# A change to a kernel

A Trainium2 kernel in raw Bass. Each change is traced through the code before it is run; then its result is given, and at the end why.

## The inputs

From the reference program:

~~~python
kernel_name = 'mk_adj_resnorm_d4_adj_r2_8dc669'
~~~

The reference program's inputs, by name, type and shape:

~~~text
x: float32 [32, 256, 256]
adj: float32 [32, 256, 256]
nodemask: bool [32, 256]
L0_gnn_W: float32 [256, 512]
L1_gnn_W1: float32 [256, 256]
L1_gnn_b1: float32 [256]
L1_gnn_W2: float32 [256, 256]
L1_gnn_b2: float32 [256]
L1_gnn_W3: float32 [256, 256]
L1_gnn_b3: float32 [256]
L2_gnn_W_qkv: float32 [256, 1536]
L2_gnn_W_out: float32 [512, 256]
L2_gnn_b_out: float32 [256]
L3_gnn_W_qk: float32 [128, 256]
L3_gnn_W_v: float32 [256, 256]
~~~

## The kernel

This version passes the check below. Parts that the changes do not touch are left out, as marked.

~~~python
from contextlib import ExitStack
import numpy as np
import concourse.bass as bass
from concourse import mybir
F32 = mybir.dt.float32
F32R = mybir.dt.float32r
ALU = mybir.AluOpType
ACT = mybir.ActivationFunctionType
AX = mybir.AxisListType
def graph_blocks_kernel(nc, x_d, adj_d, nodemask, xT_d, adjT_d, w0_d, w123_d, L1_b1, L1_b2, L1_b3, wqkv_d, wout_d,
                        L2_bout, w3_d, out):
    G, N, F = out.shape
    P = 128
    NT = N // P
    FT = F // P
    D = 64
    HEADS = wout_d.shape[0] * wout_d.shape[1] // D
    PAIRS = HEADS // 2
# ... lines 19 to 21 left out
    ADJS = 4
    QK_SCALE = D ** -0.5
    BIG = 2.0 ** 100
# ... lines 25 to 29 left out
    with ctx:
        def sb(name, shape, dt=F32):
            return ctx.enter_context(nc.sbuf_tensor(name, shape, dt))
        def sem(name):
            return ctx.enter_context(nc.semaphore(name))
# ... lines 35 to 44 left out
        one = sb("one", [1, 1])
# ... lines 46 to 50 left out
        wout = [sb(f"wout_{s}", [P, PAIRS, F], F32R) for s in "hl"]
# ... lines 52 to 68 left out
        adjT = [sb(f"adjT_{s}", [P, ADJS, NT, N], F32R) for s in "hl"]
# ... lines 70 to 91 left out
        oT = [sb(f"oT_{s}", [P, PAIRS, N], F32R) for s in "hl"]
        x3_pre = sb("x3_pre", [P, NT, F])
        x3 = sb("x3", [P, NT, F])
        x3T = [sb(f"x3T_{s}", [P, FT, N], F32R) for s in "hl"]
# ... lines 96 to 99 left out
        minus_gate = sb("minus_gate", [P, NT])
# ... lines 101 to 108 stand in the diff
        wout_raw = y_sb.rearrange("p b t f -> p (b t) f")
        early_sup, early_hidT = ([o[:, 2 * i:2 * i + 2] for o in oT] for i in range(2))
# ... lines 111 to 116 left out
        def hidT_of(g):
            return early_hidT if g == 1 else hidT
        last_qkv3 = xT_sb.rearrange("p b k n -> p b (k n)")[:, :, 0:L3C]
        def x3_of(g):
            return x1 if g == G - 1 else x3
        def qkv3_of(g):
            return last_qkv3 if g == G - 1 else qkv3
# ... lines 124 to 137 left out
        Y = 4
# ... lines 139 to 146 stand in the diff
        HID = (1, 5)
# ... lines 148 to 150 left out
        PV = (6, 7, 1, 0)
        MASK = 0
        def bank(n):
# ... lines 154 to 159 stand in the diff
        (dma_mask, dma_w3, dma_wqkv, dma_wout, dma_biases) = (
# ... lines 161 to 166 stand in the diff
        act_x3, act_y, act_last_qk = sem("act_x3"), sem("act_y"), sem("act_last_qk")
        (pe_mask, pe_w0, pe_w3, pe_xT, pe_adjT, pe_sup0, pe_self, pe_agg, pe_gcn, pe_x2T, pe_v,
         pe_qk, pe_scores, pe_probT, pe_pv, pe_y, pe_x3T, pe_proj3, pe_adjk, pe_gate_row, pe_gate_col) = (
            sem(n) for n in ("pe_mask", "pe_w0", "pe_w3", "pe_xT", "pe_adjT", "pe_sup0", "pe_self", "pe_agg",
# ... lines 171 to 173 left out
        (act_w, act_mask, act_mask_fp, act_xT, act_adjT, act_deg, act_exp_adj, act_minus_big, act_sup0, act_self,
         act_x1_hi, act_x2T, act_v, act_qk, act_exp, act_probT, act_oT, act_x3T, act_qkv3, act_gate_exp,
         act_gate_col) = (
            sem(n) for n in ("act_w", "act_mask", "act_mask_fp", "act_xT", "act_adjT", "act_deg", "act_exp_adj",
# ... lines 178 to 181 left out
        (dve_w, dve_xT, dve_adjT, dve_deg, dve_rdeg, dve_adj_sum, dve_extra, dve_sup0, dve_agg, dve_x1_pre,
         dve_x1_b3, dve_x1_lo, dve_x2_pre, dve_x2_bout, dve_x2T, dve_qk, dve_scores, dve_rsum, dve_prob, dve_oT,
         dve_x3_pre, dve_x3T, dve_k3_hi, dve_k3, dve_gate,
         dve_gate_shift, dve_gate_rsum, dve_gate_prob, dve_x4_pre) = (
            sem(n) for n in ("dve_w", "dve_xT", "dve_adjT", "dve_deg", "dve_rdeg", "dve_adj_sum", "dve_extra",
# ... lines 187 to 192 left out
        dve_last_y = sem("dve_last_y")
        def once(g):
            return min(g + 1, G)
        def nth(g, p):
            return min(PAIRS * g + p + 1, PAIRS * G)
        def nth2(g, p, i):
            return min(2 * (PAIRS * g + p) + i + 1, 2 * PAIRS * G)
        def live(g):
# ... lines 201 to 206 stand in the diff
            return bank(GATE_COL_LATE if g == G - 2 else GATE_COL)
# ... lines 208 to 216 left out
        def reuse(eng, semaphore, n):
            if n > 0:
                eng.wait_ge(semaphore, n)
# ... lines 220 to 225 stand in the diff
        def _(sp):
            def fetch(dst, src, g, semaphore):
                sp.dma_start(dst[:, g % 2], src[bass.ds(g, 1)].rearrange("g p n f -> (g p) n f")) \
# ... lines 229 to 243 left out
            def load(g):
# ... lines 245 to 247 left out
                reuse(sp, dve_adj_sum, once(g - 2))
                reuse(sp, act_deg, once(g - 2))
                reuse(sp, dve_extra, once(g - 2))
# ... lines 251 to 256 stand in the diff
                    .then_inc(dma_out[(G - 1) % 2], 16)
# ... lines 258 to 262 left out
            sp.dma_start(mask_all_u8[:, :], nodemask).then_inc(dma_mask, 16)
            load_x(0)
            def load_w0(half):
                sp.dma_start(w0_raw[:, :, (1 - half) * F:(2 - half) * F], w0_d[half]).then_inc(dma_w0[half], 16)
            def load_w123(i):
                sp.dma_start(w123_raw[:, i], w123_d[i]).then_inc(dma_w123[i], 16)
# ... lines 269 to 288 left out
            sp.dma_start(wqkv_raw[:, :, :], wqkv_d).then_inc(dma_wqkv, 16)
# ... lines 290 to 297 stand in the diff
            store_last(1)
            for b in range(2):
                sp.wait_ge(dma_out[b], 16 * (G // 2 + b))
# ... lines 301 to 358 left out
        def _(act):
            def copy(dst, src, scale=1.0):
                return nc.scalar.activation(dst, src, ACT.Copy, scale=scale)
# ... lines 362 to 397 left out
            def degrees(g):
                if not live(g):
                    return
                act.wait_ge(dma_adj[g % 2], loaded(g))
                reuse(act, dve_rdeg, once(g - 1))
                for t in range(NT):
                    last = nc.scalar.activation(adj_junk[:, t], adj_sb[:, g % 2, t], ACT.Copy,
                                                accum_out=deg[:, t:t + 1])
                last.then_inc(act_deg, 1)
            def adj_exp(g):
                if not live(g):
                    return
                act.wait_ge(dma_adj[g % 2], loaded(g))
                reuse(act, dve_extra, once(g - 1))
                nc.scalar.activation(exp_adj[:, :, :], adj_sb[:, g % 2], ACT.Exp, scale=-1.0) \
                    .then_inc(act_exp_adj, 1)
            def mask_bias(g):
# ... lines 415 to 419 left out
                for t in range(NT):
                    last = nc.scalar.activation(minus_big[:, g % 2, t], mask_row[:, g % 2], ACT.Copy,
                                                bias=-BIG, scale=big_col[:, t, g:g + 1])
# ... lines 423 to 450 left out
            def hidden(layer, g):
# ... lines 452 to 456 left out
                for h in range(FT):
                    last = nc.scalar.activation(hid_of(g)[:, h], bank(HID[layer])[:, h * N:(h + 1) * N], ACT.Relu,
                                                bias=(b1_col, b2_col)[layer][:, h:h + 1])
# ... lines 460 to 470 left out
            def values(g):
                if not live(g):
                    return
                act.wait_ge(pe_v, once(g))
                copy(v_sb[:, :, :], bank2(VALUES), scale=MIX).then_inc(act_v, 1)
# ... lines 476 to 482 left out
            def exps(g, p, i):
                if not live(g):
                    return
                act.wait_ge(dve_scores, nth2(g, p, i))
                for h in range(2):
                    last = nc.scalar.activation(prob[:, p % 2, i, h], prob[:, p % 2, i, h], ACT.Exp,
                                                bias=shift[:, p % 2, h, i:i + 1], scale=-1.0,
                                                accum_out=psum_exp[:, p % 2, h, i:i + 1])
                last.then_inc(act_exp, 1)
            def probs_t(g, p, h):
                if not live(g):
                    return
                act.wait_ge(pe_probT, nth2(g, p, h))
                copy(probT[:, p % 2, h], halves(bank(PROBT[p][h]))).then_inc(act_probT, 1)
            def out_hi(g, p):
                if not live(g):
                    return
                act.wait_ge(pe_pv, nth(g, p))
                copy(oT[0][:, p], bank(PV[p])[:, 0:N]).then_inc(act_oT, 1)
            def x3_hi(g):
# ... lines 503 to 509 stand in the diff
                act.wait_ge(pe_proj3, once(g))
                if g == G - 1:
                    copy(qkv3_of(g)[:, :, 0:2 * D], bank2(PROJ3)[:, :, 0:2 * D]).then_inc(act_last_qk, 1)
                    copy(qkv3_of(g)[:, :, 2 * D:L3C], bank2(PROJ3)[:, :, 2 * D:L3C]).then_inc(act_qkv3, 1)
                else:
                    copy(qkv3_of(g)[:, :, :], bank2(PROJ3)[:, :, 0:L3C]).then_inc(act_qkv3, 1)
            def gate_exps(g):
# ... lines 517 to 528 stand in the diff
                    return
# ... lines 530 to 535 left out
                for t in range(NT):
                    last = nc.scalar.activation(dst[:, t], src[:, t], ACT.Identity,
                                                bias=centre[:, k - 2, t:t + 1], scale=rstd[:, k, t:t + 1])
                last.then_inc(act_y if k == 3 else act_x3, 1)
            def slot(s):
# ... lines 541 to 547 left out
                x_hi(s)
# ... lines 549 to 558 stand in the diff
                adj_exp(s)
# ... lines 560 to 562 left out
                norm_apply(3, s - 5)
                sup_hi(2, s - 1)
                sup0_hi(s)
# ... lines 566 to 572 stand in the diff
                probs_t(s - 2, 1, 1)
                x2_hi(s - 1)
                norm_apply(2, s - 3)
# ... lines 576 to 587 left out
            def first_graphs():
# ... lines 589 to 602 left out
                self_copy(1)
# ... lines 604 to 613 stand in the diff
                degrees(2)
# ... lines 615 to 709 left out
                hidden_hi(0, 3)
# ... lines 711 to 723 stand in the diff
                adj_exp(4)
                sup_hi(2, 3)
                mask_bias(3)
# ... lines 727 to 733 stand in the diff
                probs_t(2, 1, 0)
                probs_t(2, 1, 1)
                norm_apply(2, 1)
# ... lines 737 to 748 left out
            def last_graphs():
# ... lines 750 to 758 left out
                out_hi(G - 2, 3)
# ... lines 760 to 765 stand in the diff
                probs_t(G - 1, 0, 1)
                probs_t(G - 1, 1, 0)
# ... lines 768 to 776 stand in the diff
# ... lines 777 to 779 left out
# ... lines 780 to 785 stand in the diff
                tail_qkv(G - 1)
                gate_exps(G - 2)
                gate_column(G - 2)
# ... lines 789 to 797 left out
        def _(dve):
            V_ = nc.vector
            def f32(ap):
                return ap.bitcast(F32)
            def lo(dst, src, hi_part):
                return V_.tensor_tensor(dst, src, f32(hi_part), ALU.subtract)
# ... lines 804 to 816 left out
            def w123_lo(i):
                weight_lo(w123[1][:, i], w123_raw[:, i], w123[0][:, i], W1 + i)
            def wout_lo():
                weight_lo(wout[1][:, :, :], wout_raw[:, :, :], wout[0][:, :, :], W_OUT)
# ... lines 821 to 826 left out
            def norm_stats(k, g):
                if not live(g):
                    return
                if k == 0:
                    dve.wait_ge(dve_x1_pre, once(g))
                if k == 1:
                    dve.wait_ge(dve_x2_pre, once(g))
                if k == 2:
                    dve.wait_ge(dve_x3_pre, once(g))
                if k == 3:
                    dve.wait_ge(dve_x4_pre, once(g))
                norm_sums(k, g, (x1_pre, x2_pre, x3_pre, x4_of(g))[k])
            def norm_mean(k, g):
                if not live(g):
                    return
                dve.wait_ge(dve_bn[k], once(g))
                for t in range(NT):
                    last = V_.bn_aggr(out=mv[:, place_of(k, g), t], in_=bn[:, place_of(k, g), t])
                last.then_inc(dve_mv[k], 1)
            def norm_apply(k, g):
# ... lines 847 to 872 left out
            def degrees(g):
                if not live(g):
                    return
                dve.wait_ge(act_deg, once(g))
                V_.tensor_scalar(rdeg[:, :], deg[:, :], DEG_EPS, None, ALU.max).then_inc(dve_deg, 1)
                dve.wait_ge(dve_deg, once(g))
                V_.reciprocal(rdeg[:, :], rdeg[:, :]).then_inc(dve_rdeg, 1)
            def adj_sum(g):
                if not live(g):
                    return
                dve.wait_ge(act_exp_adj, once(g))
                V_.tensor_tensor(exp_adj[:, :, :], exp_adj[:, :, :], adj_sb[:, g % 2], ALU.add) \
                    .then_inc(dve_adj_sum, 1)
# ... lines 886 to 898 left out
            def sup0_lo(g):
                if not live(g):
                    return
                dve.wait_ge(act_sup0, once(g))
                lo(sup_of(g)[1][:, :, :], halves(bank(SUP0)), sup_of(g)[0][:, :, :]).then_inc(dve_sup0, 1)
            def aggregate(g):
                if not live(g):
                    return
                dve.wait_ge(pe_agg, once(g))
                dve.wait_ge(act_self, once(g))
                dve.wait_ge(dve_rdeg, once(g))
                for t in range(NT):
                    last = V_.scalar_tensor_tensor(out=x1_pre[:, t], in0=bank(AGG)[:, t * F:(t + 1) * F],
                                                   scalar=rdeg[:, t:t + 1], in1=self_part[:, t],
                                                   op0=ALU.mult, op1=ALU.add)
                last.then_inc(dve_agg, 1)
# ... lines 915 to 923 left out
            def x1_bias(g):
                if not live(g):
                    return
                if g == 0:
                    dve.wait_ge(dma_biases, 16 * BIAS_DMAS)
                bias_sum(x1_b3[:, :, :], x1[:, :, :], b3_row).then_inc(dve_x1_b3, 1)
# ... lines 930 to 933 left out
            def x1_lo(g):
                if not live(g):
                    return
                dve.wait_ge(act_x1_hi, once(g))
                lo(fT_of(g)[1][:, :, :], x1[:, :, :], fT_of(g)[0][:, :, :]).then_inc(dve_x1_lo, 1)
            def sup_lo(layer, g):
                if not live(g):
                    return
                dve.wait_ge(act_sup[layer], once(g))
                lo(sup_of(g)[1][:, :, :], halves(bank(SUP[layer])), sup_of(g)[0][:, :, :]).then_inc(dve_sup[layer], 1)
            def hidden_lo(layer, g):
                if not live(g):
                    return
                dve.wait_ge(act_hid_hi[layer], once(g))
                lo(hidT_of(g)[1][:, :, :], hid_of(g)[:, :, :], hidT_of(g)[0][:, :, :]).then_inc(dve_hid[layer], 1)
# ... lines 949 to 964 left out
            def scores(g, p, i):
                if not live(g):
                    return
                dve.wait_ge(pe_scores, nth(g, p))
                dve.wait_ge(act_minus_big, once(g))
                for h in range(2):
                    last = V_.tensor_tensor_reduce(
                        out=prob[:, p % 2, i, h], in0=bank(SCORES[p] + h)[:, i * N:(i + 1) * N],
                        in1=minus_big[:, g % 2, i], scale=-QK_SCALE, scalar=3.0e38, op0=ALU.add, op1=ALU.min,
                        accum_out=shift[:, p % 2, h, i:i + 1])
                last.then_inc(dve_scores, 1)
            def recip_sums(g, p):
                if not live(g):
                    return
                dve.wait_ge(act_exp, nth2(g, p, 1))
                dve.wait_ge(act_exp, nth2(g, p, 0))
                V_.reciprocal(rsum[:, p % 2], psum_exp[:, p % 2]).then_inc(dve_rsum, 1)
            def probs(g, p, h):
                if not live(g):
                    return
                if h == 0:
                    dve.wait_ge(dve_rsum, nth(g, p))
                for i in range(NT):
                    last = V_.scalar_tensor_tensor(out=prob[:, p % 2, i, h], in0=prob[:, p % 2, i, h],
                                                   scalar=rsum[:, p % 2, h, i:i + 1], in1=extra[:, g % 2, i],
                                                   op0=ALU.mult, op1=ALU.add)
                last.then_inc(dve_prob, 1)
            def out_lo(g, p):
                if not live(g):
                    return
                dve.wait_ge(act_oT, nth(g, p))
                lo(oT[1][:, p], bank(PV[p])[:, 0:N], oT[0][:, p]).then_inc(dve_oT, 1)
            def attention_out(g):
                if not live(g):
                    return
                dve.wait_ge(pe_y, once(g))
                x3_done(dve, g - 1)
                dve.wait_ge(dve_x2_bout, once(g))
                V_.tensor_tensor(x3_pre[:, :, :], halves(bank(Y)), x2_bout[:, g % 2], ALU.add) \
                    .then_inc(dve_x3_pre, 1)
            def x3_lo(g):
# ... lines 1006 to 1012 stand in the diff
                if g == G - 1:
                    dve.wait_ge(act_last_qk, 1)
                else:
                    dve.wait_ge(act_qkv3, once(g))
                keys = qkv3_of(g)[:, :, D:2 * D]
                V_.tensor_copy(k3[:, :, 0], keys).then_inc(dve_k3_hi, 1)
                dve.wait_ge(dve_k3_hi, once(g))
                lo(k3[:, :, 1], keys, k3[:, :, 0]).then_inc(dve_k3, 1)
            def tail_gate(g):
# ... lines 1022 to 1024 left out
                for t in range(NT):
                    last = V_.tensor_tensor_reduce(
                        out=gate_junk[:, t], in0=adjk_bank(g)[:, t * P:(t + 1) * P].rearrange("p (a d) -> p a d", a=2),
                        in1=qkv3_of(g)[:, t, 0:D].unsqueeze(1).broadcast_to([P, 2, D]), scale=-QK_SCALE, scalar=0.0,
                        op0=ALU.mult, op1=ALU.add, accum_out=minus_gate[:, t:t + 1])
                last.then_inc(dve_gate, 1)
# ... lines 1031 to 1050 stand in the diff
                    y_done(dve, g - 1)
# ... lines 1052 to 1056 left out
                last.then_inc(dve_x4_pre, 1)
            def slot(s):
                scores(s - 4, 0, 0)
# ... lines 1060 to 1072 stand in the diff
                probs(s - 4, 0, 0)
# ... lines 1074 to 1079 stand in the diff
                attention_out(s - 5)
                adj_lo(s - 2)
                sup_lo(2, s - 3)
# ... lines 1083 to 1121 left out
            def first_graphs():
# ... lines 1123 to 1131 left out
                norm_stats(0, 0)
# ... lines 1133 to 1151 stand in the diff
                sup_lo(1, 0)
                norm_apply(0, 1)
# ... lines 1154 to 1157 left out
                x1_lo(1)
                gcn_out(0)
# ... lines 1160 to 1172 stand in the diff
# ... lines 1173 to 1220 left out
            def last_graphs():
                scores(G - 3, 0, 0)
                hidden_lo(0, G - 2)
# ... lines 1224 to 1233 stand in the diff
                probs(G - 3, 0, 0)
                hidden_lo(1, G - 2)
# ... lines 1236 to 1284 left out
                hidden_lo(0, G - 1)
                scores(G - 2, 0, 0)
# ... lines 1287 to 1301 stand in the diff
                attention_out(G - 3)
                norm_stats(2, G - 3)
# ... lines 1304 to 1334 left out
                qk_lo(G - 1, 2)
# ... lines 1336 to 1376 stand in the diff
                norm_apply(2, G - 1)
# ... lines 1378 to 1398 left out
        def _(pe):
# ... lines 1400 to 1409 left out
            def cut(parts, *index):
                return [a[index] for a in parts]
            A = slice(None)
            def block_of(i, size=P):
                return slice(i * size, (i + 1) * size)
            def transpose_tiles(dst, src):
                for r in range(2):
                    for t in range(2):
                        last = nc.tensor.transpose(dst[:, r * N + t * P:r * N + (t + 1) * P],
                                                   src[:, t, block_of(r)], ident[:, :])
                return last
            def keep_busy(free_bank, count):
                for _ in range(count):
                    nc.tensor.transpose(bank(free_bank)[:, 0:P], ident[:, :], ident[:, :])
# ... lines 1424 to 1460 left out
            def aggregate(g, part):
# ... lines 1462 to 1484 left out
            def support(layer, g, part):
                if not live(g):
                    return
                if part == HI:
                    weights(g, W1 + layer)
# ... lines 1490 to 1495 stand in the diff
                else:
# ... lines 1497 to 1534 left out
            def values(g, part):
                if not live(g):
# ... lines 1537 to 1548 stand in the diff
                    last = product(bank(VALUES + t), [(cut(x2T, A, k, block_of(t)), cut(wqkv, A, k, 2)) for k in range(FT)],
                                   LEFT_LATE[part], opens=part == HI, closes=part == LO)
                if part == LO:
                    last.then_inc(pe_v, 1)
            def qk(g, p):
# ... lines 1554 to 1559 left out
                else:
# ... lines 1561 to 1563 left out
                    if p == 2:
                        reuse(pe, act_oT, nth(g - 1, p))
# ... lines 1566 to 1571 stand in the diff
                last.then_inc(pe_qk, 1)
            def scores(g, p):
                if not live(g):
                    return
                if (p, g) == (0, 0):
                    pe.wait_ge(act_self, once(g + 2))
                    pe.wait_ge(dve_qk, nth(g, 0))
                else:
                    pe.wait_ge(dve_qk, nth(g, p))
                    if p == 0:
                        reuse(pe, act_probT, nth2(g - 1, p + 2, 1))
                    if p == 1:
                        reuse(pe, dve_oT, nth(g - 1, p))
# ... lines 1585 to 1591 stand in the diff
                        for h in range(2):
# ... lines 1593 to 1596 left out
                last.then_inc(pe_scores, 1)
# ... lines 1598 to 1616 stand in the diff
                    return
                if (p, g) == (2, 30):
                    pe.wait_ge(act_qk, nth(g + 1, 2))
                    pe.wait_ge(act_probT, nth2(g, 2, 1))
                    pe.wait_ge(act_probT, nth2(g, 2, 0))
                    pe.wait_ge(dve_qk, nth(g + 1, 2))
                    pe.wait_ge(act_v, once(g))
                else:
                    pe.wait_ge(act_probT, nth2(g, p, 1))
                    pe.wait_ge(act_probT, nth2(g, p, 0))
                    pe.wait_ge(act_v, once(g))
                    if p == 0:
                        pe.wait_ge(act_probT, nth2(g, p + 1, 1))
# ... lines 1630 to 1636 left out
            def project_out(g, part):
                if not live(g):
# ... lines 1639 to 1644 stand in the diff
                else:
                    pe.wait_ge(dve_oT, nth(g, 3))
                for t in range(NT):
                    last = product(bank(Y)[:, t * F:(t + 1) * F],
                                   [(cut(oT, A, p, block_of(t)), cut(wout, A, p)) for p in ((0, 1, 2), (3,))[part]],
                                   opens=part == HI and t == 0, closes=part == LO and t == NT - 1)
                if part == LO:
                    last.then_inc(pe_y, 1)
            def x3_transpose(g):
                if not live(g):
# ... lines 1655 to 1661 stand in the diff
                if part == HI:
                    weights(g, W_LAST)
                    pe.wait_ge(act_x3T, once(g))
                    pe.wait_ge(dve_scores, nth2(g + 1, 3, 1))
                    if g == G - 1:
                        pe.wait_ge(act_qkv3, once(g - 1))
                else:
                    pe.wait_ge(dve_x3T, once(g))
# ... lines 1670 to 1675 left out
            def tail_adj_k(g):
# ... lines 1677 to 1679 left out
                for t in range(NT):
# ... lines 1681 to 1684 left out
                    for k in range(NT):
                        last = mm(adjk_bank(g)[:, at:at + D], adjT[1][:, g % ADJS, k, block_of(t)], k3[:, k, 0],
# ... lines 1687 to 1693 stand in the diff
                    last = nc.tensor.transpose(bank(GATE_ROW)[0:1, t * P:(t + 1) * P], minus_gate[:, t:t + 1],
# ... lines 1695 to 1707 stand in the diff
                tail_adj_k(s - 5)
# ... lines 1709 to 1713 left out
                scores(s - 3, 0)
# ... lines 1715 to 1721 stand in the diff
                support0(s - 1, HI)
# ... lines 1723 to 1733 left out
                values(s - 3, LO)
# ... lines 1735 to 1741 stand in the diff
                x2_transpose(s - 2)
# ... lines 1743 to 1754 left out
            def first_graphs():
# ... lines 1756 to 1759 left out
                aggregate(0, LO)
                support0(1, HI)
# ... lines 1762 to 1775 stand in the diff
                hidden(1, 0, HI)
# ... lines 1777 to 1866 left out
            def last_graphs():
# ... lines 1868 to 1875 left out
# ... lines 1876 to 1882 stand in the diff
# ... lines 1883 to 1889 left out
                values(G - 2, LO)
# ... lines 1891 to 1897 stand in the diff
# ... lines 1898 to 1916 left out
# ... lines 1917 to 1924 stand in the diff
                probs_t(G - 1, 0, 1)
                probs_t(G - 1, 1, 0)
# ... lines 1927 to 1943 stand in the diff
                tail_project(G - 2, LO)
                x3_transpose(G - 1)
# ... lines 1946 to 1992 left out
~~~

## The check

Each version is built for the chip and then run in the instruction-level simulator with its race detector on. The run must end, and the outputs must be finite and agree with the reference within bounds. A version can fail by a data race, a semaphore race, a deadlock, NaN or inf, wrong values, a read of memory that it has not written, or a refusal by the build. The simulator fills memory that was never written with NaN and refuses most reads of bytes that still belong to an earlier tile.

## Change 1, to the kernel above

~~~diff
--- before.py
+++ after.py
@@ -101,8 +101,9 @@
         gate_shift = sb("gate_shift", [1, 1])
         gate_sum = sb("gate_sum", [1, 1])
         gate_rsum = sb("gate_rsum", [1, 1])
-        gate_exp = sb("gate_exp", [1, N])
-        gate_prob = sb("gate_prob", [1, N])
+        gate_row = sb("gate_row", [1, P, NT])
+        gate_exp = sb("gate_exp", [1, P, NT])
+        gate_prob = sb("gate_prob", [1, P, NT])
         gate_col = sb("gate_col", [P, NT])
         x4_pre = sb("x4_pre", [P, NT, F])
         y_sb = sb("y_sb", [P, 2, NT, F])
@@ -139,8 +140,9 @@
         X3T = 4
         PROJ3 = 0
         ADJK = 4
-        ADJK_LATE = 2
+        ADJK_LATE = 3
         GATE_COL_LATE = 3
+        X3T_LATE = 2
         GATE_ROW = 5
         GATE_COL = 5
         SUP = (5, 4, 1)
@@ -154,6 +156,8 @@
             return psum[:, n]
         def bank2(n):
             return psum[:, n:n + 2]
+        def psum_row():
+            return bank(GATE_ROW)[0:1, 0:N].rearrange("a (t p) -> a p t", t=NT)
         def halves(ap):
             return ap.rearrange("p (a b) -> p a b", a=2)
         dma_w0, dma_w123 = sems("dma_w0"), sems("dma_w123", 3)
@@ -161,6 +165,7 @@
             sem(n) for n in ("dma_mask", "dma_w3", "dma_wqkv", "dma_wout", "dma_biases"))
         dma_x, dma_adj, dma_mask_row, dma_out = (sems(n) for n in ("dma_x", "dma_adj", "dma_mask_row", "dma_out"))
         dma_xT, dma_adjT = sems("dma_xT"), sems("dma_adjT")
+        dma_gate_row, dma_gate_col = sem("dma_gate_row"), sem("dma_gate_col")
         pool_const, pool_ident = sem("pool_const"), sem("pool_ident")
         pool_var, pool_rstd = sems("pool_var", 4), sems("pool_rstd", 4)
         pool_minus, pool_centre = sems("pool_minus"), sems("pool_centre")
@@ -201,6 +206,8 @@
             return 0 <= g < G
         def loaded(g):
             return 16 * (g // 2 + 1)
+        def x3T_bank(g):
+            return bank(X3T_LATE if g == G - 2 else X3T)
         def adjk_bank(g):
             return bank(ADJK_LATE if g == G - 2 else ADJK)
         def gate_col_bank(g):
@@ -220,6 +227,7 @@
         W0, W1, W2, W3TH, W_QKV, W_OUT, W_LAST = 1, 3, 4, 5, 6, 8, 9
         BIAS_DMAS = 4
         FIRST, LAST = 5, G + 1
+        DMA_GATE = G - 3
         ACT_X3, ACT_Y = G - 3, G - 1
         block = ctx.enter_context(nc.Block())
         @block.sync
@@ -251,6 +259,14 @@
                 reuse(sp, act_minus_big, once(g - 2))
                 load_x(g)
                 load_rest(g)
+            def turn_gate(g):
+                sp.wait_ge(dve_gate, once(g))
+                reuse(sp, act_gate_exp, once(g - 1))
+                sp.dma_start(gate_row[:, :, :], minus_gate[:, :]).then_inc(dma_gate_row, 16)
+            def turn_gate_probs(g):
+                sp.wait_ge(dve_gate_prob, once(g))
+                reuse(sp, dve_x4_pre, once(g - 1))
+                sp.dma_start(gate_col[:, :], gate_prob[:, :, :]).then_inc(dma_gate_col, 16)
             def store_last(t):
                 sp.wait_ge(dve_last_y, t + 1)
                 sp.dma_start(out_d[G - 1:G, :, t:t + 1].rearrange("g p n f -> (g p) n f"), y_sb[:, (G - 1) % 2, t:t + 1]) \
@@ -290,8 +306,12 @@
             sp.dma_start(wout_raw[:, :, :], wout_d).then_inc(dma_wout, 16)
             sp.dma_start(w3_raw[:, :, :], w3_d).then_inc(dma_w3, 16)
             for k in range(2, G + 6):
+                if 0 <= k - 5 < DMA_GATE:
+                    turn_gate(k - 5)
                 if live(k):
                     load(k)
+                if 0 <= k - 5 < DMA_GATE:
+                    turn_gate_probs(k - 5)
                 if 0 <= k - 6 < G - 1:
                     store(k - 6)
             store_last(0)
@@ -503,7 +523,7 @@
                 if not live(g):
                     return
                 act.wait_ge(pe_x3T, once(g))
-                copy(x3T[0][:, :, :], halves(bank(X3T))).then_inc(act_x3T, 1)
+                copy(x3T[0][:, :, :], halves(x3T_bank(g))).then_inc(act_x3T, 1)
             def tail_qkv(g):
                 if not live(g):
                     return
@@ -517,12 +537,13 @@
                 if not live(g):
                     return
                 act.wait_ge(dve_gate_shift, once(g))
-                nc.scalar.activation(gate_exp[:, :], bank(GATE_ROW)[0:1, 0:N], ACT.Exp, bias=gate_shift[:, :],
+                row = gate_row if g < DMA_GATE else psum_row()
+                nc.scalar.activation(gate_exp[:, :, :], row[:, :, :], ACT.Exp, bias=gate_shift[:, :],
                                      scale=-1.0, accum_out=gate_sum[:, :]).then_inc(act_gate_exp, 1)
             def gate_column(g):
-                if not live(g):
-                    return
-                act.wait_ge(pe_gate_col, once(g))
+                if g < DMA_GATE:
+                    return
+                act.wait_ge(pe_gate_col, g - DMA_GATE + 1)
                 copy(gate_col[:, :], gate_col_bank(g)[:, 0:NT]).then_inc(act_gate_col, 1)
             def norm_apply(k, g):
                 if not live(g) or g >= (ACT_X3 if k == 2 else ACT_Y):
@@ -549,10 +570,10 @@
                 degrees(s)
                 exps(s - 2, 0, 0)
                 out_hi(s - 3, 3)
-                gate_exps(s - 4)
                 sup_hi(1, s - 1)
                 exps(s - 2, 0, 1)
                 qk_hi(s - 2, 2)
+                gate_exps(s - 4)
                 exps(s - 2, 1, 0)
                 hidden(1, s - 1)
                 hidden_hi(1, s - 1)
@@ -566,7 +587,6 @@
                 values(s - 2)
                 self_copy(s)
                 qk_hi(s - 2, 3)
-                gate_column(s - 4)
                 probs_t(s - 2, 0, 0)
                 probs_t(s - 2, 0, 1)
                 probs_t(s - 2, 1, 0)
@@ -604,10 +624,10 @@
                 x1_hi(0)
                 degrees(1)
                 w123_hi(2)
-                adj_exp(1)
                 sup_hi(0, 0)
                 hidden(0, 0)
                 hidden_hi(0, 0)
+                adj_exp(1)
                 wqkv_hi(0)
                 adj_hi(2)
                 x_hi(2)
@@ -711,13 +731,13 @@
                 out_hi(1, 2)
                 out_hi(1, 3)
                 adj_hi(4)
-                gate_exps(0)
                 sup_hi(1, 3)
                 exps(2, 0, 0)
                 exps(2, 0, 1)
                 exps(2, 1, 0)
                 exps(2, 1, 1)
                 qk_hi(2, 2)
+                gate_exps(0)
                 hidden(1, 3)
                 hidden_hi(1, 3)
                 self_copy(4)
@@ -727,7 +747,6 @@
                 sup0_hi(4)
                 values(2)
                 qk_hi(2, 3)
-                gate_column(0)
                 probs_t(2, 0, 0)
                 probs_t(2, 0, 1)
                 x2_hi(3)
@@ -760,6 +779,7 @@
                 exps(G - 1, 1, 0)
                 exps(G - 1, 1, 1)
                 gate_exps(G - 3)
+                values(G - 1)
                 qk_hi(G - 1, 3)
                 probs_t(G - 1, 0, 0)
                 gate_column(G - 3)
@@ -768,9 +788,7 @@
                 probs_t(G - 1, 1, 1)
                 exps(G - 1, 2, 0)
                 exps(G - 1, 2, 1)
-                x3_hi(G - 2)
                 exps(G - 1, 3, 0)
-                values(G - 1)
                 exps(G - 1, 3, 1)
                 out_hi(G - 1, 0)
                 out_hi(G - 1, 1)
@@ -780,6 +798,7 @@
                 probs_t(G - 1, 3, 1)
                 out_hi(G - 1, 2)
                 out_hi(G - 1, 3)
+                x3_hi(G - 2)
                 norm_apply(3, G - 3)
                 tail_qkv(G - 2)
                 x3_hi(G - 1)
@@ -1006,7 +1025,7 @@
                 if not live(g):
                     return
                 dve.wait_ge(act_x3T, once(g))
-                lo(x3T[1][:, :, :], halves(bank(X3T)), x3T[0][:, :, :]).then_inc(dve_x3T, 1)
+                lo(x3T[1][:, :, :], halves(x3T_bank(g)), x3T[0][:, :, :]).then_inc(dve_x3T, 1)
             def tail_k(g):
                 if not live(g):
                     return
@@ -1031,20 +1050,29 @@
             def gate_maximum(g):
                 if not live(g):
                     return
-                dve.wait_ge(pe_gate_row, once(g))
-                V_.tensor_reduce(gate_shift[:, :], bank(GATE_ROW)[0:1, 0:N], AX.X, ALU.min).then_inc(dve_gate_shift, 1)
+                if g < DMA_GATE:
+                    dve.wait_ge(dma_gate_row, 16 * once(g))
+                    V_.tensor_reduce(gate_shift[:, :], gate_row.rearrange("a p t -> a (p t)"), AX.X, ALU.min) \
+                        .then_inc(dve_gate_shift, 1)
+                else:
+                    dve.wait_ge(pe_gate_row, g - DMA_GATE + 1)
+                    V_.tensor_reduce(gate_shift[:, :], bank(GATE_ROW)[0:1, 0:N], AX.X, ALU.min) \
+                        .then_inc(dve_gate_shift, 1)
             def gate_probs(g):
                 if not live(g):
                     return
                 dve.wait_ge(act_gate_exp, once(g))
                 V_.reciprocal(gate_rsum[:, :], gate_sum[:, :]).then_inc(dve_gate_rsum, 1)
                 dve.wait_ge(dve_gate_rsum, once(g))
-                V_.tensor_scalar(gate_prob[:, :], gate_exp[:, :], gate_rsum[:, :], None, ALU.mult) \
+                V_.tensor_scalar(gate_prob[:, :, :], gate_exp[:, :, :], gate_rsum[:, :], None, ALU.mult) \
                     .then_inc(dve_gate_prob, 1)
             def tail_out(g):
                 if not live(g):
                     return
-                dve.wait_ge(act_gate_col, once(g))
+                if g < DMA_GATE:
+                    dve.wait_ge(dma_gate_col, 16 * once(g))
+                else:
+                    dve.wait_ge(act_gate_col, g - DMA_GATE + 1)
                 if g == G - 1:
                     dve.wait_ge(act_qkv3, once(g))
                 else:
@@ -1060,13 +1088,12 @@
                 hidden_lo(0, s - 3)
                 scores(s - 4, 0, 1)
                 out_lo(s - 5, 2)
-                gate_maximum(s - 6)
                 x1_bias(s - 3)
                 out_lo(s - 5, 3)
-                gate_probs(s - 6)
                 scores(s - 4, 1, 0)
                 sup_lo(1, s - 3)
                 x_lo(s - 2)
+                gate_maximum(s - 6)
                 scores(s - 4, 1, 1)
                 recip_sums(s - 4, 0)
                 qk_lo(s - 4, 2)
@@ -1074,6 +1101,7 @@
                 probs(s - 4, 0, 1)
                 degrees(s - 2)
                 hidden_lo(1, s - 3)
+                gate_probs(s - 6)
                 adj_sum(s - 2)
                 recip_sums(s - 4, 1)
                 probs(s - 4, 1, 0)
@@ -1133,19 +1161,19 @@
                 norm_mean(0, 0)
                 norm_apply(0, 0)
                 adj_lo(1)
+                x1_lo(0)
+                w123_lo(0)
+                sup0_lo(1)
+                sup_lo(0, 0)
+                degrees(1)
                 adj_sum(0)
-                w123_lo(0)
                 adj_extra(0)
-                x1_lo(0)
-                degrees(1)
-                sup0_lo(1)
-                x1_bias(0)
-                sup_lo(0, 0)
+                w123_lo(1)
+                hidden_lo(0, 0)
                 aggregate(1)
-                w123_lo(1)
                 relu_residual(1)
                 norm_stats(0, 1)
-                hidden_lo(0, 0)
+                x1_bias(0)
                 w123_lo(2)
                 x_lo(2)
                 norm_mean(0, 1)
@@ -1160,13 +1188,13 @@
                 norm_stats(1, 0)
                 norm_mean(1, 0)
                 norm_apply(1, 0)
-                wout_lo()
                 degrees(2)
-                adj_sum(1)
                 sup_lo(0, 1)
                 x2_lo(0)
+                adj_sum(1)
                 adj_lo(2)
                 adj_extra(1)
+                wout_lo()
                 w3_lo()
                 hidden_lo(0, 1)
                 sup0_lo(2)
@@ -1224,10 +1252,10 @@
                 out_lo(G - 4, 2)
                 scores(G - 3, 0, 1)
                 scores(G - 3, 1, 0)
-                gate_maximum(G - 5)
                 out_lo(G - 4, 3)
                 scores(G - 3, 1, 1)
                 x_lo(G - 1)
+                gate_maximum(G - 5)
                 sup_lo(1, G - 2)
                 recip_sums(G - 3, 0)
                 x1_bias(G - 2)
@@ -1287,15 +1315,15 @@
                 scores(G - 2, 0, 1)
                 scores(G - 2, 1, 0)
                 scores(G - 2, 1, 1)
-                gate_maximum(G - 4)
-                gate_probs(G - 4)
                 out_lo(G - 3, 2)
                 sup_lo(1, G - 1)
                 recip_sums(G - 2, 0)
+                gate_maximum(G - 4)
                 adj_extra(G - 1)
                 out_lo(G - 3, 3)
                 probs(G - 2, 0, 0)
                 probs(G - 2, 0, 1)
+                gate_probs(G - 4)
                 qk_lo(G - 2, 2)
                 hidden_lo(1, G - 1)
                 recip_sums(G - 2, 1)
@@ -1336,41 +1364,41 @@
                 scores(G - 1, 0, 1)
                 tail_gate(G - 3)
                 scores(G - 1, 1, 0)
+                scores(G - 1, 1, 1)
                 out_lo(G - 2, 2)
-                scores(G - 1, 1, 1)
                 recip_sums(G - 1, 0)
                 gate_maximum(G - 3)
                 out_lo(G - 2, 3)
                 probs(G - 1, 0, 0)
                 probs(G - 1, 0, 1)
                 recip_sums(G - 1, 1)
-                attention_out(G - 2)
                 gate_probs(G - 3)
                 probs(G - 1, 1, 0)
                 probs(G - 1, 1, 1)
                 qk_lo(G - 1, 3)
-                norm_stats(2, G - 2)
                 tail_out(G - 3)
-                norm_mean(2, G - 2)
                 scores(G - 1, 2, 0)
                 scores(G - 1, 2, 1)
-                norm_apply(2, G - 2)
                 scores(G - 1, 3, 0)
                 scores(G - 1, 3, 1)
                 recip_sums(G - 1, 2)
-                x3_lo(G - 2)
-                norm_stats(3, G - 3)
                 probs(G - 1, 2, 0)
                 probs(G - 1, 2, 1)
                 recip_sums(G - 1, 3)
-                norm_mean(3, G - 3)
                 probs(G - 1, 3, 0)
                 probs(G - 1, 3, 1)
+                attention_out(G - 2)
+                norm_stats(2, G - 2)
+                norm_mean(2, G - 2)
+                norm_stats(3, G - 3)
+                norm_mean(3, G - 3)
                 out_lo(G - 1, 0)
                 out_lo(G - 1, 1)
+                norm_apply(2, G - 2)
                 x2_bias(G - 1)
                 out_lo(G - 1, 2)
                 out_lo(G - 1, 3)
+                x3_lo(G - 2)
                 attention_out(G - 1)
                 norm_stats(2, G - 1)
                 norm_mean(2, G - 1)
@@ -1490,6 +1518,7 @@
                     if layer == 2:
                         reuse(pe, dve_qk, nth(g - 1, layer))
                     if layer == 1:
+                        reuse(pe, dve_gate, once(g - 3))
                         pe.wait_ge(act_hid_hi[0], once(g))
                     if layer == 2:
                         pe.wait_ge(act_hid_hi[1], once(g))
@@ -1537,12 +1566,8 @@
                     return
                 if part == HI:
                     weights(g, W_QKV + 1)
-                    if g == 31:
-                        pe.wait_ge(act_probT, nth2(g, 1, 1))
-                        pe.wait_ge(act_x2T, once(g))
-                    else:
-                        pe.wait_ge(act_x2T, once(g))
-                        pe.wait_ge(dve_scores, nth2(g, 1, 1))
+                    pe.wait_ge(act_x2T, once(g))
+                    pe.wait_ge(dve_scores, nth2(g, 1, 1))
                 else:
                     pe.wait_ge(dve_x2T, once(g))
                 for t in range(NT):
@@ -1566,6 +1591,9 @@
                         reuse(pe, dve_oT, nth(g - 1, p))
                     if p == 0:
                         pe.wait_ge(act_x2T, once(g))
+                    if (p, g) == (3, G - 1):
+                        pe.wait_ge(act_oT, nth(g - 1, 3))
+                        pe.wait_ge(dve_oT, nth(g - 1, 3))
                 for i in range(2):
                     last = product(bank(QK[p])[:, i * N:(i + 1) * N],
                                    [(cut(wqkv, A, k, i, block_of(p)), cut(x2T, A, k)) for k in range(FT)])
@@ -1585,7 +1613,8 @@
                     if p == 3:
                         pe.wait_ge(act_probT, nth2(g, p - 3, 1))
                     if p == 2:
-                        reuse(pe, act_gate_col, once(g - 2))
+                        if g - 2 >= DMA_GATE:
+                            pe.wait_ge(act_gate_col, g - 2 - DMA_GATE + 1)
                         pe.wait_ge(dve_x2_pre, once(g + 1))
                 for n, (left, right) in enumerate(ALL):
                     for i in range(NT):
@@ -1598,19 +1627,16 @@
             def probs_t(g, p, h):
                 if not live(g):
                     return
-                if (p, h, g) == (0, 0, 31):
-                    pe.wait_ge(dve_prob, nth2(g, 0, 0))
-                else:
-                    pe.wait_ge(dve_prob, nth2(g, p, h))
-                    if p == 1 and h == 1:
-                        pe.wait_ge(act_probT, nth2(g, p - 1, 0))
-                    if p == 2 and h == 1:
-                        pe.wait_ge(act_qk, nth(g + 1, p - 2))
-                        pe.wait_ge(dve_qk, nth(g + 1, p - 2))
-                    if p == 0 and h == 0:
-                        pe.wait_ge(act_v, once(g))
-                    if p == 3 and h == 1:
-                        reuse(pe, act_qkv3, once(g - 1 if g < G - 1 else g - 2))
+                pe.wait_ge(dve_prob, nth2(g, p, h))
+                if p == 1 and h == 1:
+                    pe.wait_ge(act_probT, nth2(g, p - 1, 0))
+                if p == 2 and h == 1:
+                    pe.wait_ge(act_qk, nth(g + 1, p - 2))
+                    pe.wait_ge(dve_qk, nth(g + 1, p - 2))
+                if p == 0 and h == 0:
+                    pe.wait_ge(act_v, once(g))
+                if p == 3 and h == 1:
+                    reuse(pe, act_qkv3, once(g - 1 if g < G - 1 else g - 2))
                 transpose_tiles(bank(PROBT[p][h]), prob[:, p % 2, :, h]).then_inc(pe_probT, 1)
             def attend(g, p):
                 if not live(g):
@@ -1639,6 +1665,8 @@
                     return
                 if part == HI:
                     weights(g, W_OUT)
+                    if g == G - 2:
+                        pe.wait_ge(dve_scores, nth2(g + 1, 2, 1))
                     pe.wait_ge(dve_oT, nth(g, 2))
                     pe.wait_ge(dve_oT, nth(g, 1))
                     pe.wait_ge(dve_oT, nth(g, 0))
@@ -1655,7 +1683,7 @@
                     return
                 pe.wait_ge(dve_scores, nth2(g + 1, 2, 1))
                 x3_done(pe, g)
-                transpose_tiles(bank(X3T), x3_of(g)).then_inc(pe_x3T, 1)
+                transpose_tiles(x3T_bank(g), x3_of(g)).then_inc(pe_x3T, 1)
             def tail_project(g, part):
                 if not live(g):
                     return
@@ -1687,7 +1715,7 @@
                                   start=False, stop=k == NT - 1)
                 last.then_inc(pe_adjk, 1)
             def gate_row(g):
-                if not live(g):
+                if g < DMA_GATE:
                     return
                 pe.wait_ge(dve_gate, once(g))
                 for t in range(NT):
@@ -1695,13 +1723,12 @@
                                                ident[:, :])
                 last.then_inc(pe_gate_row, 1)
             def gate_column(g):
-                if not live(g):
+                if g < DMA_GATE:
                     return
                 pe.wait_ge(dve_gate_prob, once(g))
                 pe.wait_ge(act_gate_exp, once(g))
-                pe.wait_ge(dve_x2_pre, once(g + 3))
                 for t in range(NT):
-                    last = nc.tensor.transpose(gate_col_bank(g)[:, t:t + 1], gate_prob[:, block_of(t)], one[:, :])
+                    last = nc.tensor.transpose(gate_col_bank(g)[:, t:t + 1], gate_prob[:, :, t], one[:, :])
                 last.then_inc(pe_gate_col, 1)
             def slot(s):
                 hidden(0, s - 2, HI)
@@ -1715,7 +1742,6 @@
                 scores(s - 3, 1)
                 attend(s - 4, 2)
                 attend(s - 4, 3)
-                gate_row(s - 5)
                 support(1, s - 2, HI)
                 support(1, s - 2, LO)
                 qk(s - 3, 2)
@@ -1735,7 +1761,6 @@
                 aggregate(s - 1, HI)
                 aggregate(s - 1, LO)
                 qk(s - 3, 3)
-                gate_column(s - 5)
                 probs_t(s - 3, 0, 0)
                 probs_t(s - 3, 0, 1)
                 probs_t(s - 3, 1, 0)
@@ -1762,14 +1787,14 @@
                 support0(1, LO)
                 self_product(1)
                 keep_busy(7, 4)
-                aggregate(1, HI)
                 keep_busy(7, 3)
                 mix(0, HI)
                 mix(0, LO)
+                aggregate(1, HI)
                 aggregate(1, LO)
                 hidden(0, 0, HI)
                 hidden(0, 0, LO)
-                keep_busy(7, 11)
+                keep_busy(7, 9)
                 support(1, 0, HI)
                 support(1, 0, LO)
                 keep_busy(7, 4)
@@ -1876,7 +1901,6 @@
                 scores(G - 2, 1)
                 attend(G - 3, 2)
                 attend(G - 3, 3)
-                gate_row(G - 4)
                 support(1, G - 1, HI)
                 support(1, G - 1, LO)
                 values(G - 2, HI)
@@ -1891,7 +1915,6 @@
                 gcn_out(G - 1, HI)
                 gcn_out(G - 1, LO)
                 qk(G - 2, 3)
-                gate_column(G - 4)
                 probs_t(G - 2, 0, 0)
                 probs_t(G - 2, 0, 1)
                 probs_t(G - 2, 1, 0)
@@ -1917,8 +1940,8 @@
                 attend(G - 2, 2)
                 attend(G - 2, 3)
                 gate_row(G - 3)
-                project_out(G - 2, HI)
-                project_out(G - 2, LO)
+                values(G - 1, HI)
+                values(G - 1, LO)
                 qk(G - 1, 3)
                 gate_column(G - 3)
                 probs_t(G - 1, 0, 0)
@@ -1927,17 +1950,17 @@
                 probs_t(G - 1, 1, 1)
                 scores(G - 1, 2)
                 scores(G - 1, 3)
-                values(G - 1, HI)
-                x3_transpose(G - 2)
-                values(G - 1, LO)
                 attend(G - 1, 0)
                 attend(G - 1, 1)
+                project_out(G - 2, HI)
                 probs_t(G - 1, 2, 0)
                 probs_t(G - 1, 2, 1)
+                project_out(G - 2, LO)
                 probs_t(G - 1, 3, 0)
                 probs_t(G - 1, 3, 1)
                 attend(G - 1, 2)
                 attend(G - 1, 3)
+                x3_transpose(G - 2)
                 project_out(G - 1, HI)
                 project_out(G - 1, LO)
                 tail_project(G - 2, HI)
~~~

### Trace

1. Hunks in order.
- Buffers: adds `gate_row` [1,P,NT]; reshapes `gate_exp` and `gate_prob` to [1,P,NT].
- Banks: `ADJK_LATE` 2→3, new `X3T_LATE` 2, helpers `psum_row` and `x3T_bank`.
- Semaphores and constant: `dma_gate_row`, `dma_gate_col`, `DMA_GATE = G - 3`.
- SP: `turn_gate`, `turn_gate_probs` and their calls around `load(k)`.
- ACT: `x3_hi` bank, `gate_exps` source, `gate_column` only for g >= DMA_GATE; moves `gate_exps`, `adj_exp(1)`, `values(G-1)`, `x3_hi(G-2)`.
- DVE: `x3_lo` bank, `gate_maximum`, `gate_probs`, `tail_out` waits; many moves in the first and last graphs, with `attention_out(G-2)` now late.
- PE: `dve_gate` wait in `support` layer 1; changed waits in `values`, `qk`, `scores`, `probs_t`, `project_out`; `gate_row` and `gate_column` only for late graphs, dropping a `dve_x2_pre` wait; `project_out(G-2)` moved behind `attend(G-1, 0)` and `attend(G-1, 1)`; `x3_transpose(G-2)` moved behind `attend(G-1, 3)`.

The literals 31 and (2, 30) in the old code fit G = 32, so DMA_GATE = 29.

2. Gate row by DMA. `minus_gate[:, :]` is [128,2], 256 fp32. `gate_row` is one partition with 128 x 2 = 256 elements, in p-then-t order on both sides. The DMA takes SBUF on each side, no cast, issued from SP. Whether the builder accepts [128,2] into [1,128,2] is not stated by the Trainium skill, so no verdict rests on it. The increment is 16, and for g=0, 14, 28 the DVE waits for 16, 240, 464. Could two transfers share the count in flight? `turn_gate(g)` waits `dve_gate` g+1, and `gate_maximum(g-1)` consumed 16*g through the chain ending in `act_gate_exp`, which `reuse(sp, act_gate_exp, once(g - 1))` names. Only one is in flight.

3. WAR on `gate_row`: ACT reads it in `gate_exps(g-1)`; the SP wait on `act_gate_exp` covers that, and ACT had waited for `dve_gate_shift`, covering the DVE read. `gate_col`: SP waits `dve_x4_pre` for g-1 before overwriting. `tail_out` waits 16*once(g), full increments. At g=29, ACT waits `pe_gate_col` >= 1, and PE increments it first for g=29. The numbering matches; g=31 gives 3.

4. PSUM row for g=29..31: `psum_row()` views bank 5 as [1,128,2] with element (p,t) at t*128+p, matching the PE transposes into `t * P:(t + 1) * P`. `gate_prob[:, :, t]` is [1,128] with step 2, transposed against a 1x1 `one`. Values land in column t. The minimum over 256 elements does not depend on order.

5. Removed PE waits. `gate_row(s - 5)` carried `dve_gate`, which protected bank 4 between `tail_adj_k(s-5)` and `support(1, s-2)`. Now `reuse(pe, dve_gate, once(g - 3))` with g=s-2 names exactly s-5: g=3 waits 1, g=31 waits 29. `scores(g,2)` drops `act_gate_col` for g < 31; the graphs g - 2 < 29 whose columns it named no longer write gate columns into bank 5. At g=31 it waits for 1, which is g=29's copy. `gate_column(29)` dropped `dve_x2_pre` 32, but PE has already run `qk(G-1, ...)`, which needs x2T of graph 31, made from x2_pre of graph 31. That bank is free.

6. SP deadlock? In trip k=5: `turn_gate(0)`, `load(5)`, `turn_gate_probs(0)`. In trip k=20: gate 15, load 20, store 14. In trip k=33: gate 28, no load, store 27. `load(k)` needs `dve_extra` once(k-2), the extra of graph g+3 for g=k-5. `tail_out(g)` needs the SP to pass that load. The slot positions of `adj_extra` and `tail_out` are left out, so the steady order cannot be checked. In `last_graphs`, `adj_extra(G-1)` stands ahead of `gate_probs(G-4)`. The printed lines show no cycle.

7. Last graphs, bank 4. `project_out(30, HI)` writes bank Y=4 after `scores(31, 2)`; the added `dve_scores` nth2(31,2,1) = 2*126+2 = 254 covers the SCORES[2] readers. `x3_transpose(30)` into bank 2 comes after `x3_done(30)`, whose DVE work now stands behind all scores and probs of graph 31, and after `attend(31, 3)`, which waits the probT copies and `act_v`. `tail_project(30)` in banks 0 and 1 comes after `project_out(31)`, which waits `dve_oT(31,3)`, itself after `act_oT`. PV[2] and PV[3] have been drained.

8. Last graphs, the SBUF operand of `project_out(30)`. It reads `cut(oT, A, p, block_of(t))` for p in (0,1,2) in HI. `oT` is declared `[P, PAIRS, N]`: one copy per hi/lo half, with no graph index. The writer is ACT `out_hi(g, p)`, printed whole: `act.wait_ge(pe_pv, nth(g, p))`, then `copy(oT[0][:, p], ...)`. There is no wait on `pe_y`. So is graph 30's read finished before graph 31's write?
The old PE order was `attend(30,3)`, `project_out(30, HI/LO)`, then `attend(31,0)`. Matmuls complete in program order, so `pe_pv` for (31,0) implied the projection was done. The new PE order is `attend(31,0)`, `attend(31,1)`, `project_out(30, HI)`, `probs_t(31,2,0)`, `probs_t(31,2,1)`, `project_out(30, LO)`.
`pe_pv` reaches nth(31,0) = 4*31+0+1 = 125 at the end of `attend(31,0)`, before `project_out(30, HI)` issues.

9. Does something else hold ACT back? The printed ACT sequence is `exps(31,3,0)`, `exps(31,3,1)`, `out_hi(31,0)`, `out_hi(31,1)`. The waits are `dve_scores` for (31,3,1), then `pe_pv` 125 and 126. `dve_scores(31,3,1)` depends on PE `scores(31,3)`, issued ahead of `attend(31,0)`. The DVE's `attention_out(30)`, which waits `pe_y`, stands after `scores(31,3,1)` on its queue and so does not precede that increment. Nothing ACT has waited on at `out_hi(31,0)` or `out_hi(31,1)` comes from `project_out(30)` or later. Hidden lines inside `attend` could delay `pe_pv`, but could not put it after a later PE instruction.
Thus ACT writes `oT_h[:, 0]` and `oT_h[:, 1]` while PE reads those bytes for graph 30, with no ordering edge. It would also mix graph 31's hi part with graph 30's lo part.

10. The DVE side: `out_lo(31,0)` writes `oT[1]` after `attention_out(30)`, which waits `pe_y` 31, so the lo half is safe. `out_hi(31,2)` waits `pe_pv` (31,2), behind `project_out(30, LO)` on PE, also safe. Only the hi pairs 0 and 1 are exposed.

11. Weighing: the gate DMA path has closed waits in the printed lines; its shape pairing and the hidden `adj_extra` position leave a small doubt. The unordered `oT[0]` write in `out_hi(G-1, 0)` against the read in `project_out(G-2, HI)` exists on every schedule. The forecast is a data race on `oT_h` near the last graph.

Verdict before the run: it fails with a data race (chance of passing: 5 in 100).

### Result

The version failed with a data race.

~~~text
RaceCondition: Single-core race (core 0)
WRITE(oT_h) without proper synchronization with prior op READ(oT_h) which is PE instruction #10041, but this WRITE is only synchronized with PE instructions through #10035.
Prior Instruction I-23466 :  PE Matmult out=[dt.float32@psum_set+2048:[[4096, 128], [1, 256]]] in=[dt.float32r@wout_l_set:[[1024, 128], [1, 256]], dt.float32r@oT_h_set:[[1024, 128], [1, 128]]] start_tensor_calc=False stop_tensor_calc=False tile_size=(128, 128) tile_position=(0, 0) 
Current Instruction I-5023 : ACT Activation wait:S[pe_pv]>=125 out=[dt.float32r@oT_h_set:[[1024, 128], [1, 256]]] in=[dt.float32@psum_set+3072:[[4096, 128], [1, 256]], 0, 1, 0] func=ActivationFunctionType.Copy  update:S[act_oT]++1
~~~

## Trying a fix

Steps 8 and 9 found this: the Activation waiting `pe_pv` >= 125 is `out_hi(31, 0)`, and PE Matmult #10041 belongs to `project_out(30, HI)`. ACT needs `pe_y` >= 31 before its first `oT[0]` write; that also covers pair 1 and keeps the new PE order.

~~~diff
--- before.py
+++ after.py
@@ -519,4 +519,6 @@
                     return
                 act.wait_ge(pe_pv, nth(g, p))
+                if (g, p) == (G - 1, 0):
+                    act.wait_ge(pe_y, once(g - 1))
                 copy(oT[0][:, p], bank(PV[p])[:, 0:N]).then_inc(act_oT, 1)
             def x3_hi(g):
~~~

`pe_y` 31 follows both halves of graph 30's projection. The PE reaches it after `probs_t(31, 2, 1)`, whose probabilities need only exponentials that ACT issued before `out_hi(31, 0)`, so the printed lines show no cycle. Increment 32 needs later `act_oT` counts, so the wait has no semaphore race. The remaining risk is a hidden wait in `attend`, or a second race among the many moved late-graph instructions, which the first one hid. Chance of passing: 82 in 100.

The patched version passed the check.

The run confirms the added order and that no wait deadlocks, on the simulator; the patched version was not run on a chip. It cures the fault and keeps the PE order, but gives up overlap: `pe_y` counts the LO half too, which reads only pair 3. "need only exponentials" leaves out an input: `probs` also adds `extra`, which `probs(31, 0, 0)`, earlier on the DVE queue, already reads. `probs_t(31, 2, 1)` itself also waits for `act_qk` and `dve_qk` at 128, which `qk_hi(31, 3)` and `qk_lo(31, 3)` reach without needing `out_hi(31, 0)`.

## Why change 1 failed

The rule, from the Trainium skill's architecture overview, is that engines run independently and need a semaphore between them. Before the change, in-order matmul completion let the `pe_pv` count stand for the finished projection, although `out_hi` had no wait on `pe_y`.

A chip is exposed too: an early ACT copy would feed graph 31's values to graph 30's projection (not run).

The trace in hindsight. Steps 8 and 9 decided it, and the message bears them out. Recounted: 16, 240 and 464 in step 2, the waits 1 and 29 in step 5, 254 in step 7. Step 6 rested on left-out lines for the place of `adj_extra` and `tail_out`; step 7 did not see the value of `SCORES`. The patched version keeps the gate DMA path, so its result settles step 2's doubt about the [128,2] to [1,128,2] pairing and the SP deadlock question, for build and simulator only. Step 10's exposed pair 1 is not named by the message and was not run separately; the one wait covers it through ACT's queue order.

To carry over. When a read on one engine is moved behind instructions whose semaphore another engine uses before rewriting the same bytes, check that the counted increment still comes after the read, or that another wait orders the write after it.
